# A change to a kernel

A Trainium2 kernel in raw Bass. Each change is traced through the code before it is run; then its result is given, and at the end why.

## The inputs

From the reference program:

~~~python
kernel_name = 'mk_xattn_ffn_d4_seqx_r4_135bb7'
~~~

The reference program's inputs, by name, type and shape:

~~~text
x: float32 [16, 112, 256]
ctx_1024: float32 [16, 375, 256]
mask_BxSxS2_bk1: bool [16, 112, 375]
mask_Bx1xS2_ik0: int32 [16, 1, 375]
L0_xattn_Wk: float32 [256, 256]
L0_xattn_bk: float32 [256]
L0_xattn_Wq: float32 [256, 256]
L0_xattn_bq: float32 [256]
L0_xattn_Wc: float32 [256, 256]
L0_xattn_bc: float32 [256]
L0_ffn_Wr: float32 [256, 8]
L0_ffn_W1: float32 [8, 256, 1024]
L0_ffn_b1: float32 [8, 1024]
L0_ffn_W2: float32 [8, 1024, 256]
L0_ffn_b2: float32 [8, 256]
L1_xattn_Wq: float32 [256, 16, 64]
L1_xattn_Wk: float32 [256, 16, 64]
L1_xattn_Wv: float32 [256, 16, 64]
L1_xattn_Wo: float32 [16, 64, 256]
L1_xattn_proj: float32 [128, 64]
L1_ffn_w1: float32 [8, 256, 128]
L1_ffn_b1: float32 [8, 128]
L1_ffn_w2: float32 [8, 128, 256]
L1_ffn_b2: float32 [8, 256]
L1_ffn_centroids: float32 [8, 256]
L1_ffn_w_route: float32 [8, 256]
L2_xattn_Wq: float32 [256, 1024]
L2_xattn_Wk: float32 [256, 1024]
L2_xattn_Wv: float32 [256, 1024]
L2_xattn_Wo: float32 [1024, 256]
L2_xattn_bo: float32 [256]
L2_ffn_rw1: float32 [256, 256]
L2_ffn_rb1: float32 [256]
L2_ffn_rw2: float32 [256, 8]
L2_ffn_rb2: float32 [8]
L2_ffn_ew1: float32 [8, 256, 512]
L2_ffn_eb1: float32 [8, 512]
L2_ffn_ew2: float32 [8, 512, 256]
L2_ffn_eb2: float32 [8, 256]
L3_xattn_Wq: float32 [256, 256]
L3_xattn_bq: float32 [256]
L3_xattn_Wk: float32 [256, 256]
L3_xattn_bk: float32 [256]
L3_xattn_Wv: float32 [256, 256]
L3_xattn_bv: float32 [256]
L3_xattn_Wo: float32 [256, 256]
L3_xattn_bo: float32 [256]
L3_ffn_Wg: float32 [256, 8]
L3_ffn_bg: float32 [8]
L3_ffn_W1: float32 [8, 256, 256]
L3_ffn_b1: float32 [8, 256]
L3_ffn_W2: float32 [8, 256, 256]
L3_ffn_b2: float32 [8, 256]
~~~

## The kernel

This version passes the check below. Parts that the changes do not touch are left out, as marked.

~~~python
from contextlib import ExitStack
import numpy as np
import concourse.bass as bass
from concourse import mybir
F32 = mybir.dt.float32
F16 = mybir.dt.float16
U32 = mybir.dt.uint32
ALU = mybir.AluOpType
ACT = mybir.ActivationFunctionType
AX = mybir.AxisListType
B, S, D = 16, 112, 256
SK, KT, KP = 375, 3, 125
DC = D // 128
# ... lines 14 to 21 left out
HI, LO = 0, 1
PARTS = ((LO, HI), (HI, LO), (HI, HI))
WS = 64.0
# ... lines 25 to 34 left out
    def sb(self, name, shape, dt=F32):
        return self.stack.enter_context(self.nc.sbuf_tensor(f"{self.tag}_{name}", shape, dt))
# ... lines 37 to 69 left out
def layernorm_phase(nc, tag, X, XT, ident, xn=None, fetch=None, prepare=None):
    HB = B // 2
    with ExitStack() as st:
# ... lines 73 to 81 left out
        stats_done, mv_done, std_done, rstd_done = (m.sem(n) for n in ("stats", "mv", "std", "rstd"))
        xn_done, turned, evacuated, eps_done = (m.sem(n) for n in ("xn", "turned", "evac", "eps"))
        with nc.Block() as block:
            if fetch is not None:
                @block.sync
                def _(sp):
                    fetch(sp)
            if prepare is not None:
                @block.gpsimd
                def _(pool):
                    prepare(pool)
            @block.vector
            def _(dve):
                def statistics(i):
                    for b in range(i * HB, (i + 1) * HB):
                        dve.bn_stats(stats[:, b, :], X[:, b, :]).then_inc(stats_done, 1)
                    dve.wait_ge(stats_done, (i + 1) * HB)
                    for b in range(i * HB, (i + 1) * HB):
                        dve.bn_aggr(mean_var[:, b, :], stats[:, b, :]).then_inc(mv_done, 1)
                def invert(i):
                    dve.wait_ge(std_done, i + 1)
                    dve.reciprocal(rstd[:, i * HB:(i + 1) * HB], std[:, i * HB:(i + 1) * HB]).then_inc(rstd_done, 1)
                def normalise(i):
                    dve.wait_ge(rstd_done, i + 1)
                    for b in range(i * HB, (i + 1) * HB):
                        dve.tensor_scalar(xn[:, b, :], X[:, b, :], mean_var[:, b, 0:1], rstd[:, b:b + 1],
                                          ALU.subtract, ALU.mult).then_inc(xn_done, 1)
                dve.memset(eps[:, :], LN_EPS).then_inc(eps_done, 1)
                statistics(0)
                statistics(1)
                invert(0)
                normalise(0)
                invert(1)
                normalise(1)
            @block.scalar
            def _(act):
                act.wait_ge(eps_done, 1)
                act.activation(warm[:, :], eps[:, :], ACT.Sqrt)
                for i in range(2):
                    act.wait_ge(mv_done, (i + 1) * HB)
                    act.activation(std[:, i * HB:(i + 1) * HB], mean_var[:, i * HB:(i + 1) * HB, 1], ACT.Sqrt,
                                   bias=eps[:, 0:1]).then_inc(std_done, 1)
                for g in range(G):
                    for c in range(DC):
                        act.wait_ge(turned, g * DC + c + 1)
                        act.copy(XT[:, c, g * GW:(g + 1) * GW], banks[g * DC + c][:, 0:GW]).then_inc(evacuated, 1)
                act.wait_ge(evacuated, G * DC)
            @block.tensor
            def _(pe):
                for g in range(G):
                    for c in range(DC):
                        for t in range(GT):
                            if c == 0:
                                pe.wait_ge(xn_done, g * GT + t + 1)
                            mm = pe.transpose(banks[g * DC + c][:, t * S:(t + 1) * S],
                                              xn[:, g * GT + t, c * 128:(c + 1) * 128], ident[0:S, 0:S])
                        mm.then_inc(turned, 1)
def attention_phase(nc, tag, X, XT, ident, ctxT, Wq, Wk, Wo, bo, bq=None, bk=None, Wv=None, bv=None,
                    ctx=None, scratch=None, hd=16, mask=None, mask_kind=None):
    C = H * hd // 128
    step = 32 if hd == 16 else 64
    HB = 128 // step
    NB = H // HB
    VW = H * hd
    VN = min(VW, 512)
    kv = [("q", c, 0) for c in range(C)] + [("k", c, 0) for c in range(C)]
    if Wv is not None:
        kv += [("v", j, n) for j in range(KT) for n in range(VW // VN)]
    NP = len(kv)
    scale = -float(hd) ** -0.5
    QK = 2 * C
    if hd == 16:
        NPASS, KH = 1, H // 2
        q_slots = [(0, 64 * r + 16 * i, r, 2, (HI, LO, HI)[i]) for r in range(2) for i in range(3)]
        k_slots = [(0, 64 * r + 16 * i, r, 2, (HI, HI, LO)[i]) for r in range(2) for i in range(3)]
    else:
        NPASS, KH = 2, H
# ... lines 159 to 165 stand in the diff
        wk = m.sb("wk", [128, DC, H * hd])
        wv = m.sb("wv", [128, DC, VW]) if Wv is not None else None
        wo = m.sb("wo", [128, NB, D])
        bqT = m.sb("bqT", [128, C]) if bq is not None else None
        bkT = m.sb("bkT", [128, C]) if bk is not None else None
        bv_bc = m.sb("bv_bc", [128, VW]) if bv is not None else None
        bo_bc = m.sb("bo_bc", [S, D])
        kc = m.sb("kc", [128, 2, DC, SK])
# ... lines 174 to 180 stand in the diff
        v = m.sb("v", [KP, 2, KT, VW])
        least = m.sb("least", [S, 2, H])
        total = m.sb("total", [S, 2, H])
        inv = m.sb("inv", [S, 2, H])
        if mask is not None:
            mask_raw = m.sb("mask_raw", [S, 2, SK], mask.dtype)
            mask_add = m.sb("mask_add", [S, 2, SK])
            masked = m.sb("masked", [S, 2, SK])
        weights_in, zeroed = m.sem("weights_in"), m.sem("zeroed")
        stack_in = [m.sem("stack_in0"), m.sem("stack_in1")]
        parts_made, parts_out, bias_scaled = (m.sem(n) for n in ("parts_made", "parts_out", "bias_scaled"))
        kc_in = [m.sem("kc_in0"), m.sem("kc_in1")]
        v_in = [m.sem("v_in0"), m.sem("v_in1")]
        mask_in = [m.sem("mask_in0"), m.sem("mask_in1")]
        mask_made = m.sem("mask_made")
        w_hi, w_split, kc_hi, kc_split = (m.sem(n) for n in ("w_hi", "w_split", "kc_hi", "kc_split"))
        projected, evacuated = m.sem("projected"), m.sem("evacuated")
        scored, least_done, exp_done, inv_done, P_done = (
            m.sem(n) for n in ("scored", "least", "exp", "inv", "P_done"))
        turned, PT_done, av_done, y_done, out_done, x_done = (
            m.sem(n) for n in ("turned", "PT_done", "av", "y", "out", "x_done"))
        sp_waited, pool_waited, dve_waited, biased = m.sem("sp_waited"), m.sem("pool_waited"), m.sem("dve_waited"), m.sem("biased")
        half = NB // 2
        n_weights = 4 + (Wv is not None) + (bq is not None) + (bk is not None) + (bv is not None)
        if hd == 16:
            n_weights += 3
        def bodies(eng, body):
            body(0, 0)
            with eng.Fori(0, (B - 4) // 2) as i:
                body(i * 2 + 1, 1)
                body(i * 2 + 2, 0)
            for b in range(B - 3, B):
                body(b, b % 2)
        first = lambda b: isinstance(b, int) and b == 0
        last = lambda b: isinstance(b, int) and b == B - 1
        PER = 2 if hd == 64 else 1
        QK_STEP, OUT_STEP = (H - QK // PER, 6) if hd == 64 else (10, 6)
        def units(b, h):
            n = QK + h - 1
            if QK <= n < NP and not last(b):
                return [(b + 1, n)]
            n = PER * (h - QK_STEP)
            if 0 <= n < QK and not (isinstance(b, int) and b >= B - 2):
                return [(b + 2, n + i) for i in range(PER)]
            return []
        def load_keys(sp, b, u):
            sp.dma_start(kc[:, u, :, :], ctxT[b].rearrange("(c p) s -> p c s", p=128)).then_inc(kc_in[u], 16)
        def load_rest(sp, b, u):
            if ctx is not None:
                if not (isinstance(b, int) and b < 2):
                    sp.wait_ge(av_done, H * (b - 1))
                sp.dma_start(v[:, u, :, :], ctx[b].rearrange("(j p) d -> p j d", p=KP)).then_inc(v_in[u], 16)
            if mask is not None:
                src = mask[b] if mask_kind == "per_query" else mask[b].to_broadcast([S, SK])
                sp.dma_start(mask_raw[:, u, :], src).then_inc(mask_in[u], 16)
        def fetch(sp):
            sp.dma_start(bo_bc[:, :], bo.unsqueeze(0).to_broadcast([S, D])).then_inc(weights_in, 16)
            sp.dma_start(wq[:, :, :], chunked(Wq)).then_inc(weights_in, 16)
            sp.dma_start(wk[:, :, :], chunked(Wk)).then_inc(weights_in, 16)
            if hd == 16:
                for a in range(4):
                    sp.wait_ge(zeroed, 1)
                    sp.dma_start(wo[32 * a:32 * a + 16, :, :],
                                 Wo.rearrange("(n a d) m -> a d n m", a=4, d=16)[a]).then_inc(weights_in, 16)
            else:
                sp.dma_start(wo[:, :, :], chunked(Wo)).then_inc(weights_in, 16)
            if Wv is not None:
                sp.dma_start(wv[:, :, :], chunked(Wv)).then_inc(weights_in, 16)
            if bq is not None:
                sp.dma_start(bqT[:, :], bq).then_inc(weights_in, 16)
            if bk is not None:
                sp.dma_start(bkT[:, :], bk).then_inc(weights_in, 16)
            if bv is not None:
                sp.dma_start(bv_bc[:, :], bv.unsqueeze(0).to_broadcast([128, VW])).then_inc(weights_in, 16)
            for b in range(2):
                load_keys(sp, b, b)
                load_rest(sp, b, b)
        def prepare(pool):
            if hd == 16:
# ... lines 260 to 264 left out
        PT = m.sb("PT", [KP, 2, KT, S])
        yT = m.sb("yT", [128, 2, NB, S])
        raw = m.sb("raw", [128, 2, SK])
        q_parts = m.sb("q_parts", [128, 2, C, S], F16)
        k_parts = m.sb("k_parts", [128, 2, C, SK], F16)
# ... lines 270 to 272 left out
        p_bank = [m.bank("p0"), m.bank("p1")]
        with nc.Block() as block:
            @block.sync
            def _(sp):
                def stack(b, u):
                    if not (isinstance(b, int) and b < 2):
                        sp.wait_ge(stack_in[u], 16 * NSLOT * (b // 2) if isinstance(b, int) else (b - u) * (8 * NSLOT))
                        sp.sem_inc(sp_waited, 1)
                    sp.wait_ge(parts_made, QK * (b + 1))
                    rows = lambda d: d[u].rearrange("n (c p) s -> p n c s", p=128)
                    for part in range(2):
                        sp.dma_start(rows(q_dram)[:, part], q_parts[:, part, :, :]).then_inc(parts_out, 16)
                        sp.dma_start(rows(k_dram)[:, part], k_parts[:, part, :, :]).then_inc(parts_out, 16)
                    sp.wait_ge(parts_out, (b + 1) * 64)
                    sp.sem_inc(sp_waited, 1)
                    if not (isinstance(b, int) and b < 2):
                        sp.wait_ge(scored, H * (b - 1))
                    elif hd == 16:
                        sp.wait_ge(zeroed, 3)
                    for dram, out, slots in ((q_dram, q, q_slots), (k_dram, k, k_slots)):
                        heads = dram[u].rearrange("n (h d) s -> n d h s", d=hd)
                        for n, p0, h0, by, part in slots:
                            if out is q:
                                dst = q[p0:p0 + hd, u, n, h0::by, :]
                            else:
                                dst = k[p0:p0 + hd, u, :, :]
                            sp.dma_start(dst, heads[part][:, h0::by, :]).then_inc(stack_in[u], 16)
                def body(b, u):
                    if split:
                        sp.wait_ge(kc_split, b - 1)
                    else:
                        sp.wait_ge(projected, NP * (b - 1))
                    sp.sem_inc(sp_waited, 1)
                    load_keys(sp, b, u)
                    stack(b - 1, 1 - u)
                    if mask is not None:
                        sp.wait_ge(mask_made, b - 1)
                        sp.sem_inc(sp_waited, 1)
                    load_rest(sp, b, u)
                stack(0, 0)
                body(2, 0)
                body(3, 1)
                with sp.Fori(2, B // 2) as i:
                    body(i * 2, 0)
                    body(i * 2 + 1, 1)
                stack(B - 1, 1)
            @block.gpsimd
            def _(pool):
                def part(b, n):
                    kind, c, _ = kv[n]
                    width, parts = (S, q_parts) if kind == "q" else (SK, k_parts)
                    pool.wait_ge(evacuated, NP * b + n + 1)
                    pool.tensor_tensor(parts[:, LO, c, :], raw[:, n % 2, 0:width], parts[:, HI, c, :],
                                       ALU.subtract).then_inc(parts_made, 1)
                def scale_P(b, u, h):
                    pool.wait_ge(inv_done, H * b + h + 1)
                    pool.sem_inc(pool_waited, 1)
                    pool.tensor_scalar(P[:, h % 4, :], P[:, h % 4, :], inv[:, u, h:h + 1], 1.0,
                                       ALU.mult, ALU.mult).then_inc(P_done, 1)
                def low(b, u):
                    pool.wait_ge(kc_hi, b + 1)
                    pool.tensor_tensor(kc16[:, u, LO, :, :], kc[:, u, :, :], kc16[:, u, HI, :, :],
                                       ALU.subtract).then_inc(kc_split, 1)
                def body(b, u):
                    for h in range(H):
                        if h == QK_STEP - 2 and split and not (isinstance(b, int) and b >= B - 2):
                            low(b + 2, u)
                        if h == 12:
                            pool.tensor_tensor(X[:, b, :], X[:, b, :], bo_bc[:, :], ALU.add).then_inc(biased, 1)
                        if h < H - 2:
                            scale_P(b, u, h + 2)
                        elif not last(b):
                            scale_P(b + 1, 1 - u, h + 2 - H)
                        if h > 0:
                            for b2, n in units(b, h - 1):
                                if n < QK:
                                    part(b2, n)
                        elif not first(b):
                            for b2, n in units(b - 1, H - 1):
                                if n < QK:
                                    part(b2, n)
                pool.wait_ge(weights_in, 16 * n_weights)
                if split:
                    low(0, 0)
                if bq is not None:
                    pool.tensor_scalar(bqT[:, :], bqT[:, :], scale, None, ALU.mult).then_inc(bias_scaled, 1)
                for n in range(QK):
                    part(0, n)
                if split:
                    low(1, 1)
                for n in range(QK):
                    part(1, n)
                scale_P(0, 0, 0)
                scale_P(0, 0, 1)
                bodies(pool, body)
            @block.scalar
            def _(act):
                def evacuate(b, u, n):
                    kind, c, w = kv[n]
                    act.wait_ge(projected, NP * b + n + 1)
                    src = p_bank[n % 2]
                    if kind != "v":
                        if not (first(b) and n < 2):
                            act.wait_ge(parts_made, QK * b + n - 1)
                        width, by = (S, scale) if kind == "q" else (SK, 1.0 / WS if split else 1.0)
                        bias = bqT if kind == "q" else bkT
                        if n == 0 and not first(b):
                            act.wait_ge(parts_out, b * 64)
                        parts = q_parts if kind == "q" else k_parts
                        for dst in (parts[:, HI, c, :], raw[:, n % 2, 0:width]):
                            if bias is not None:
                                mv = act.activation(dst, src[:, 0:width], ACT.Identity, bias=bias[:, c:c + 1], scale=by)
                            else:
                                mv = act.mul(dst, src[:, 0:width], by)
                        mv.then_inc(evacuated, 1)
                    elif bv is None:
                        if not (isinstance(b, int) and b < 2):
                            act.wait_ge(av_done, H * (b - 1))
                        act.mul(v[:, u, c, w * VN:(w + 1) * VN], src[0:KP, 0:VN], 1.0 / WS).then_inc(evacuated, 1)
                def high(b, u):
                    act.wait_ge(kc_in[u], 16 * (b // 2) + 16 if isinstance(b, int) else (b - u) * 8 + 16)
                    if not (isinstance(b, int) and b < 2):
                        act.wait_ge(projected, NP * (b - 1))
                    act.copy(kc16[:, u, HI, :, :], kc[:, u, :, :]).then_inc(kc_hi, 1)
                def exp(b, u, h):
                    act.wait_ge(least_done, H * b + h + 1)
                    if not (first(b) and h < 4):
                        act.wait_ge(turned, H * b + h - 3)
                    src = s_bank[h % 2][0:S, 0:SK] if mask is None else masked[:, h % 2, :]
                    act.activation(P[:, h % 4, :], src, ACT.Exp, bias=least[:, u, h:h + 1], scale=-1.0,
                                   accum_out=total[:, u, h:h + 1]).then_inc(exp_done, 1)
                def take_y(b, u, hf):
                    act.wait_ge(av_done, H * b + 8 * hf + 8)
                    if not (first(b) or (isinstance(b, int) and b == 1)) and hf == 0:
                        act.wait_ge(out_done, b - 1)
                    act.copy(yT[:, u, hf * half:(hf + 1) * half, :],
                             y_bank[hf][:, 0:half * S].rearrange("p (n s) -> p n s", n=half)).then_inc(y_done, 1)
                def body(b, u):
                    for h in range(H):
                        if h == QK_STEP - 2 and split and not (isinstance(b, int) and b >= B - 2):
                            high(b + 2, u)
                        if h < H - 3:
                            exp(b, u, h + 3)
                        elif not last(b):
                            exp(b + 1, 1 - u, h + 3 - H)
                        for b2, n in units(b, h):
                            if not (kv[n][0] == "v" and bv is not None):
                                evacuate(b2, 1 - u if n >= QK else u, n)
                        if h == 1 and not first(b):
                            take_y(b - 1, 1 - u, 1)
                        if h == 9:
                            take_y(b, u, 0)
                if bq is not None:
                    act.wait_ge(bias_scaled, 1)
                act.wait_ge(weights_in, 16 * n_weights)
# ... lines 428 to 434 stand in the diff
                if split:
                    high(1, 1)
                for n in range(QK):
                    evacuate(1, 1, n)
                for h in range(3):
                    exp(0, 0, h)
                bodies(act, body)
                take_y(B - 1, 1, 1)
            @block.vector
            def _(dve):
                def make_mask(b, u):
                    dve.wait_ge(mask_in[u], 16 * (b // 2) + 16 if isinstance(b, int) else (b - u) * 8 + 16)
                    if mask_kind == "per_query":
                        dve.tensor_scalar(mask_add[:, u, :], mask_raw[:, u, :], BIG, None, ALU.mult).then_inc(mask_made, 1)
                    else:
                        dve.tensor_scalar(mask_add[:, u, :], mask_raw[:, u, :], 0, BIG, ALU.is_equal,
                                          ALU.mult).then_inc(mask_made, 1)
                def value_bias(b, u, n):
                    _, j, w = kv[n]
# ... lines 454 to 461 stand in the diff
                        dve.tensor_reduce(least[:, u, h:h + 1], s_bank[h % 2][0:S, 0:SK], AX.X,
                                          ALU.min).then_inc(least_done, 1)
                        return
                    if h == 0:
                        dve.wait_ge(mask_made, b + 1)
                    if not (first(b) and h < 2):
                        dve.wait_ge(exp_done, H * b + h - 1)
                    dve.sem_inc(dve_waited, 1)
                    dve.tensor_tensor_reduce(masked[:, h % 2, :], s_bank[h % 2][0:S, 0:SK], mask_add[:, u, :], 1.0,
                                             3e38, ALU.add, ALU.min, least[:, u, h:h + 1]).then_inc(least_done, 1)
                def invert(b, u, h):
                    dve.wait_ge(exp_done, H * b + h + 1)
                    dve.reciprocal(inv[:, u, h:h + 1], total[:, u, h:h + 1]).then_inc(inv_done, 1)
                def take_PT(b, u, h):
                    dve.wait_ge(turned, H * b + h + 1)
                    if not (first(b) and h < 2):
                        dve.wait_ge(av_done, H * b + h - 1)
                    dve.tensor_copy(PT[:, h % 2, :, :],
                                    t_bank[h % 2][0:KP, 0:KT * S].rearrange("p (j s) -> p j s", j=KT)).then_inc(PT_done, 1)
                def add_out(b, u):
                    dve.wait_ge(out_done, b + 1)
                    dve.wait_ge(biased, b + 1)
                    dve.tensor_tensor(X[:, b, :], p_bank[1][0:S, 0:D], X[:, b, :], ALU.add).then_inc(x_done, 1)
                def body(b, u):
                    for h in range(H):
                        if mask is not None and h == 2 and not last(b):
                            make_mask(b + 1, 1 - u)
                        if h < H - 3:
                            least_of(b, u, h + 3)
                        elif not last(b):
                            least_of(b + 1, 1 - u, h + 3 - H)
                        if h < H - 2:
                            invert(b, u, h + 2)
                        elif not last(b):
                            invert(b + 1, 1 - u, h + 2 - H)
                        for b2, n in units(b, h):
                            if kv[n][0] == "v" and bv is not None:
                                value_bias(b2, 1 - u, n)
                        take_PT(b, u, h)
                        if h == OUT_STEP + 1 and not first(b):
                            add_out(b - 1, 1 - u)
                dve.memset(y_bank[0][:, :], 0.0).then_inc(x_done, 1)
# ... lines 504 to 510 stand in the diff
                if mask is not None:
                    make_mask(0, 0)
                for n in range(NP):
                    if kv[n][0] == "v" and bv is not None:
                        value_bias(0, 0, n)
                for h in range(3):
                    least_of(0, 0, h)
                invert(0, 0, 0)
                invert(0, 0, 1)
                bodies(dve, body)
                add_out(B - 1, 1)
                dve.wait_ge(x_done, 2 + B)
            @block.tensor
            def _(pe):
                def project(b, u, n):
                    kind, c, w = kv[n]
                    out = p_bank[n % 2]
                    if n == 0:
                        pe.wait_ge(kc_in[u], 16 * (b // 2) + 16 if isinstance(b, int) else (b - u) * 8 + 16)
                        if not first(b):
                            pe.wait_ge(evacuated, NP * b)
                        if not first(b) and not (isinstance(b, int) and b == 1):
                            pe.wait_ge(x_done, b)
                    elif kind == "v" and bv is not None and kv[n - 1][0] == "k":
                        pe.wait_ge(evacuated, NP * b + n)
                    elif n >= 2:
                        pe.wait_ge(evacuated, NP * b + n - 1)
                    if split and kind != "q":
                        pe.wait_ge(w_split, 1 + (kind == "v"))
                        pe.wait_ge(kc_split, b + 1)
                        n_mm = 0
                        for x, z in PARTS:
                            for i in range(DC):
                                flags = dict(start=n_mm == 0, stop=n_mm == len(PARTS) * DC - 1)
                                if kind == "k":
                                    mm = pe.matmul(out[:, 0:SK], wk16[:, z, i, c * 128:(c + 1) * 128],
                                                   kc16[:, u, x, i, :], **flags)
                                else:
                                    mm = pe.matmul(out[0:KP, 0:VN], kc16[:, u, x, i, c * KP:(c + 1) * KP],
                                                   wv16[:, z, i, w * VN:(w + 1) * VN], **flags)
                                n_mm += 1
                        mm.then_inc(projected, 1)
                        return
                    for i in range(DC):
                        if kind == "q":
                            mm = pe.matmul(out[:, 0:S], wq[:, i, c * 128:(c + 1) * 128],
                                           XT[:, i, bass.ds(b * S, S)], start=i == 0, stop=i == DC - 1)
                        elif kind == "k":
                            mm = pe.matmul(out[:, 0:SK], wk[:, i, c * 128:(c + 1) * 128], kc[:, u, i, :],
                                           start=i == 0, stop=i == DC - 1)
                        else:
                            mm = pe.matmul(out[0:KP, 0:VN], kc[:, u, i, c * KP:(c + 1) * KP],
                                           wv[:, i, w * VN:(w + 1) * VN], start=i == 0, stop=i == DC - 1)
                    mm.then_inc(projected, 1)
                def score(b, u, h):
                    if h == 0:
                        pe.wait_ge(stack_in[u], 16 * NSLOT * (b // 2 + 1) if isinstance(b, int) else (b - u + 2) * (8 * NSLOT))
                    if not (first(b) and h < 2):
                        pe.wait_ge(exp_done if mask is None else least_done, H * b + h - 1)
                    for n in range(NPASS):
                        mm = pe.matmul(s_bank[h % 2][0:S, 0:SK], q[:, u, NPASS - 1 - n, h, :], k[:, u, h * KH // H, :],
                                       start=n == 0, stop=n == NPASS - 1)
                    mm.then_inc(scored, 1)
                def turn(b, u, h):
                    pe.wait_ge(P_done, H * b + h + 1)
                    if not (first(b) and h < 2):
                        pe.wait_ge(PT_done, H * b + h - 1)
                    for j in range(KT):
                        mm = pe.transpose(t_bank[h % 2][0:KP, j * S:(j + 1) * S],
                                          P[:, h % 4, j * KP:(j + 1) * KP], ident[0:S, 0:S])
                    mm.then_inc(turned, 1)
                def weigh(b, u, h):
                    pe.wait_ge(PT_done, H * b + h + 1)
                    if h == 0:
                        pe.wait_ge(evacuated, NP * (b + 1))
                    if h == 0 and ctx is not None:
# ... lines 587 to 590 left out
                    for j in range(KT):
                        mm = pe.matmul(y_bank[h // 8][p0:p0 + hd, blk * S:(blk + 1) * S],
                                       v[:, u, j, h * hd:(h + 1) * hd], PT[:, h % 2, j, :],
                                       start=j == 0, stop=j == KT - 1)
                    mm.then_inc(av_done, 1)
                def out_product(b, u):
# ... lines 597 to 599 left out
                    else:
                        pe.wait_ge(evacuated, NP * B if isinstance(b, int) and b == B - 2 else NP * (b + 3))
                    for n in range(NB):
                        mm = pe.matmul(p_bank[1][0:S, 0:D], yT[:, u, n, :], wo[:, n, :], start=n == 0, stop=n == NB - 1)
# ... lines 604 to 633 left out
def linear_attention_phase(nc, tag, X, XT, ident, ctxT, WqT, WkT, projT, Wv, Wo):
    DH, M, EPS = 64, 128, 1e-3
# ... lines 636 to 638 left out
    VN = H * DH // 512
    VC = DH + 1
    units = [("k", j, n) for j in range(KT) for n in range(KN)] + \
            [("v", j, n) for j in range(KT) for n in range(VN)] + [("q", g, 0) for g in range(H // 4)]
    NU, NK, NV = len(units), KT * KN, KT * VN
    with ExitStack() as st:
        m = Mem(nc, st, tag)
        wkf = m.sb("wkf", [128, 2, DC, H * M], F16)
        wv16 = m.sb("wv16", [128, 2, DC, H * DH], F16)
        wqf = m.sb("wqf", [128, 2, DC, H * M], F16)
        XT16 = m.sb("XT16", [128, 2, DC, B * S], F16)
        wv = m.sb("wv", [128, DC, H * DH])
        wo = m.sb("wo", [128, NPAIR, D])
        kc = m.sb("kc", [128, 2, DC, SK])
        kc16 = m.sb("kc16", [128, 2, 2, DC, SK], F16)
# ... lines 654 to 667 left out
        with ExitStack() as st2:
# ... lines 669 to 671 left out
            def fetch(sp):
# ... lines 673 to 677 left out
                sp.dma_start(wv[:, :, :], chunked(Wv)).then_inc(weights_in, 16)
# ... lines 679 to 687 left out
            with nc.Block() as block:
                @block.gpsimd
                def _(pool):
                    pool.wait_ge(x_hi, 1)
                    pool.tensor_tensor(XT16[:, LO, :, :], XT[:, :, :], XT16[:, HI, :, :], ALU.subtract).then_inc(x_split, 1)
# ... lines 693 to 707 left out
                def _(act):
                    act.copy(XT16[:, HI, :, :], XT[:, :, :]).then_inc(x_hi, 1)
                    n = 0
                    for w in range(2):
                        for pr in range(NPAIR):
                            for c in range(DC):
                                act.wait_ge(folded, n + 1)
                                cols = slice(pr * 2 * M, (pr + 1) * 2 * M)
                                act.mul((wkf, wqf)[w][:, HI, c, cols], u_bank[n % 4][:, 0:2 * M],
                                        RATIO * WS).then_inc(fold_evac, 1)
                                n += 1
                    act.wait_ge(weights_in, 32)
                    act.mul(wv16[:, HI, :, :], wv[:, :, :], WS).then_inc(fold_evac, 1)
                    act.wait_ge(fold_evac, n + 1)
                @block.vector
                def _(dve):
                    n = 0
                    for wf in (wkf, wqf):
                        for pr in range(NPAIR):
                            for c in range(DC):
                                dve.wait_ge(fold_evac, n + 1)
                                cols = slice(pr * 2 * M, (pr + 1) * 2 * M)
                                dve.scalar_tensor_tensor(wf[:, LO, c, cols], u_bank[n % 4][:, 0:2 * M], RATIO * WS,
                                                         wf[:, HI, c, cols], ALU.mult, ALU.subtract).then_inc(fold_low, 1)
                                n += 1
                    dve.wait_ge(fold_evac, n + 1)
                    dve.scalar_tensor_tensor(wv16[:, LO, :, :], wv[:, :, :], WS, wv16[:, HI, :, :], ALU.mult,
                                             ALU.subtract).then_inc(wv_split, 1)
        kp = m.sb("kp", [KP, 4, 512])
        kp16 = m.sb("kp16", [KP, 2, KT, H * M], F16)
        v16 = m.sb("v16", [KP, 2, KT, H, VC], F16)
# ... lines 739 to 747 left out
        with nc.Block() as block:
# ... lines 749 to 757 left out
            def _(pool):
                pool.memset(v16[:, HI, :, :, DH:VC], 1.0).then_inc(ones_made, 1)
                pool.memset(v16[:, LO, :, :, DH:VC], 0.0).then_inc(ones_made, 1)
                def low(b, u):
                    pool.wait_ge(kc_hi, b + 1)
                    pool.tensor_tensor(kc16[:, u, LO, :, :], kc[:, u, :, :], kc16[:, u, HI, :, :],
                                       ALU.subtract).then_inc(kc_split, 1)
                def feature_low(b, u, n):
                    _, j, w = units[n]
                    pool.wait_ge(k_hi, NK * b + n + 1)
                    pool.tensor_tensor(kp16[:, LO, j, w * 512:(w + 1) * 512], kp[:, n % 4, :],
                                       kp16[:, HI, j, w * 512:(w + 1) * 512],
# ... lines 770 to 778 left out
            def _(act):
                def high(b, u):
# ... lines 781 to 783 left out
                    act.copy(kc16[:, u, HI, :, :], kc[:, u, :, :]).then_inc(kc_hi, 1)
                def body(b, u):
                    if not last(b):
                        high(b + 1, 1 - u)
                    for n in range(NK):
# ... lines 789 to 792 left out
                        act.copy(kp16[:, HI, j, w * 512:(w + 1) * 512], kp[:, n % 4, :]).then_inc(k_hi, 1)
                    for n in range(NK, NK + NV):
                        _, j, w = units[n]
                        act.wait_ge(unit_done, NU * b + n + 1)
                        act.mul(v16[:, HI, j, w * 8:(w + 1) * 8, 0:DH],
                                u_bank[(u * NU + n) % 4][0:KP, 0:512].rearrange("p (h d) -> p h d", d=DH),
                                1.0 / WS).then_inc(v_evac, 1)
# ... lines 800 to 806 left out
            def _(dve):
                def take(b, u, n, dst, rows, cols, sem, ws=1.0):
# ... lines 809 to 811 left out
                    dve.tensor_scalar(dst, u_bank[(u * NU + n) % 4][0:rows, 0:cols], 0.0, EPS * ws, ALU.max,
                                      ALU.add).then_inc(sem, 1)
                def divide(b, u, hf):
# ... lines 815 to 819 left out
                    dve.tensor_tensor(attT[:, 4 * hf:4 * hf + 4, :], num_bank[:, 0:4 * S].rearrange("p (n s) -> p n s", s=S),
                                      rden[:, :].rearrange("p (n s) -> p n s", s=S), ALU.mult).then_inc(att_done, 1)
                def add_out(b):
                    dve.wait_ge(out_done, b + 1)
                    dve.tensor_tensor(X[:, b, :], num_bank[0:S, 0:D], X[:, b, :], ALU.add).then_inc(x_done, 1)
                def body(b, u):
                    for n in range(NK):
# ... lines 827 to 829 left out
                        take(b, u, n, kp[:, n % 4, :], KP, 512, k_evac, WS)
                    if not first(b):
                        divide(b - 1, 1 - u, 1)
                    for n in range(NK, NK + NV):
                        _, j, w = units[n]
                        dve.wait_ge(v_evac, NV * b + n - NK + 1)
                        dve.scalar_tensor_tensor(v16[:, LO, j, w * 8:(w + 1) * 8, 0:DH],
                                                 u_bank[(u * NU + n) % 4][0:KP, 0:512].rearrange("p (h d) -> p h d", d=DH),
                                                 1.0 / WS, v16[:, HI, j, w * 8:(w + 1) * 8, 0:DH], ALU.mult,
# ... lines 839 to 841 left out
                    for g in range(H // 4):
                        take(b, u, NK + NV + g, qp[:, u, 4 * g:4 * g + 4, :].rearrange("p n s -> p (n s)"),
                             128, 4 * S, q_evac, WS)
# ... lines 845 to 850 left out
            def _(pe):
                def evacuated(b, n):
# ... lines 853 to 861 left out
                def unit(b, u, n):
# ... lines 863 to 865 left out
                    if not (first(b) and n < 4):
                        evacuated(b, n - 4)
# ... lines 868 to 878 left out
                    else:
                        wt = wkf if kind == "k" else wv16
                        n_mm = 0
                        for a, z in PARTS:
                            for c in range(DC):
                                mm = pe.matmul(out[0:KP, 0:512], kc16[:, u, a, c, j * KP:(j + 1) * KP],
# ... lines 885 to 949 left out
def router_phase(nc, tag, X, XT, gates, ident, iota8, kind, b2, Wr=None, bias=None, cent=None,
                 rw1=None, rb1=None, hots=None, weights=None, xn=None, add_xn=False):
    LW = 2 * E if kind == "cos" else E
    with ExitStack() as st:
# ... lines 954 to 1009 left out
        with nc.Block() as block:
            if add_xn:
                @block.gpsimd
                def _(pool):
                    for t in range(B):
                        pool.tensor_tensor(X[:, t, :], X[:, t, :], xn[:, t, :], ALU.add).then_inc(added, 1)
# ... lines 1016 to 1100 left out
            def _(dve):
# ... lines 1102 to 1110 left out
                if kind == "cos":
                    dve.tensor_tensor_reduce(cjunk[:, :], cn[:, :], cn[:, :], 1.0, 0.0, ALU.mult, ALU.add,
# ... lines 1113 to 1116 left out
                    dve.tensor_scalar(cn[:, :], cn[:, :], cstat[:, 2:3], None, ALU.mult).then_inc(c_scaled, 1)
# ... lines 1118 to 1126 left out
                if kind == "cos":
                    step(dve.tensor_copy(grouped(both[:, :, :]), tokens[:, :, :, 0:LW]))
                    step(dve.tensor_tensor(logits[:, :, :], both[:, :, 0:E], wide(xstat[:, 2, :].unsqueeze(2)), ALU.mult))
                    step(dve.tensor_tensor(logits[:, :, :], logits[:, :, :], both[:, :, E:LW], ALU.add))
                elif bias is not None:
                    step(dve.tensor_tensor(grouped(logits[:, :, :]), tokens[:, :, :, 0:E],
                                           bias_bc[:, :].unsqueeze(1).unsqueeze(1).to_broadcast([S, G, GT, E]), ALU.add))
# ... lines 1134 to 1140 left out
                else:
# ... lines 1142 to 1147 left out
                    if kind == "two":
                        step(dve.tensor_tensor(hot2[:, :, :], lane, wide(wheref[:, :, 1:2]), ALU.is_equal))
                        step(dve.tensor_tensor(hot[:, :, :], hot1[:, :, :], hot2[:, :, :], ALU.add))
# ... lines 1151 to 1155 left out
                else:
                    dve.tensor_tensor(ex[:, :, :], logits[:, :, :], wide(best[:, :, 0:1]), ALU.subtract).then_inc(sub_done, 1)
                    dve.wait_ge(exp_done, 1)
                    if kind != "prob":
                        step(dve.tensor_tensor(ex[:, :, :], ex[:, :, :], hot[:, :, :], ALU.mult))
                    step(dve.tensor_reduce(total[:, :], ex[:, :, :], AX.X, ALU.add))
                    step(dve.reciprocal(total[:, :], total[:, :]))
                    dve.tensor_tensor(out, (hot if kind == "prob" else ex)[:, :, :], wide(total[:, :].unsqueeze(2)),
                                      ALU.mult).then_inc(gates_done, 1)
                if weights is not None:
                    dve.wait_ge(gates_done, 1)
                    for n, w in enumerate(weights):
                        step(dve.tensor_tensor(ex[:, :, :], out, (hot1, hot2)[n][:, :, :], ALU.mult))
                        step(dve.tensor_reduce(w[:, :], ex[:, :, :], AX.X, ALU.add))
                    return
                base = B if kind == "cos" else 0
                for t in range(B):
                    dve.wait_ge(out_done, base + t + 1)
                    dve.tensor_tensor(X[:, t, :], ob[t % 2][0:S, 0:D], X[:, t, :], ALU.add).then_inc(x_done, 1)
                dve.wait_ge(x_done, B)
def ffn_phase(nc, tag, X, XT, gates, W1, b1, W2, F, func):
# ... lines 1177 to 1179 left out
    with ExitStack() as st:
# ... lines 1181 to 1194 left out
        with nc.Block() as block:
# ... lines 1196 to 1268 left out
            def _(dve):
                def body(i):
                    for s in range(SG):
                        u, g = divmod(s, G)
                        for t in range(GT):
# ... lines 1274 to 1277 left out
                            dve.scalar_tensor_tensor(out=X[:, b, :], in0=o_bank[t][0:S, 0:D],
                                                     scalar=gates[:, :, :].rearrange("s e b -> s (e b)")[:, bass.ds((i * 2 + u) * B + b, 1)],
                                                     in1=X[:, b, :], op0=ALU.mult, op1=ALU.add).then_inc(x_done, 1)
                turns(dve, body)
                dve.wait_ge(x_done, E * B)
def dispatch_phase(nc, tag, X, gates, b2, ident, xn, hots, slots, tile_expert, xg, cleared, TS):
    K = len(hots)
    JMAX = B * S // TS
    with ExitStack() as st:
        m = Mem(nc, st, tag)
        before = m.sb("before", [S, S])
# ... lines 1289 to 1311 left out
        with nc.Block() as block:
# ... lines 1313 to 1360 left out
            def _(dve):
# ... lines 1362 to 1368 left out
                else:
                    dve.tensor_tensor(hot[:, :, :], hots[0][:, :, :], hots[1][:, :, :], ALU.add).then_inc(hot_done, 1)
# ... lines 1371 to 1374 left out
                for b in range(B):
                    step(dve.tensor_tensor(cum[:, b + 1, :], cum[:, b, :], tot[:, b, :], ALU.add))
# ... lines 1377 to 1379 left out
                step(dve.tensor_reduce(tiles[:, :], filled[:, :, :], AX.X, ALU.add))
                for e in range(E):
                    step(dve.tensor_tensor(start[:, e + 1:e + 2], start[:, e:e + 1], tiles[:, e:e + 1], ALU.add))
                step(dve.tensor_scalar(start_row[:, :], start[:, 0:E], float(TS), None, ALU.mult))
                step(dve.tensor_tensor(row[:, :, :], prefix_bank[0:S, 0:B * E].rearrange("s (b e) -> s b e", e=E),
                                       cum[:, 0:B, :], ALU.add))
                step(dve.tensor_tensor(row[:, :, :], row[:, :, :],
                                       start_row[:, :].unsqueeze(1).to_broadcast([S, B, E]), ALU.add))
                for k in range(K):
                    step(dve.tensor_tensor(picked[:, :, :], row[:, :, :], hots[k][:, :, :], ALU.mult))
                    step(dve.tensor_reduce(slotf[:, :], picked[:, :, :], AX.X, ALU.add))
# ... lines 1391 to 1394 left out
                step(dve.tensor_reduce(expert[:, :], passed[:, :, :], AX.X, ALU.add))
                step(dve.tensor_scalar(expert[:, :], expert[:, :], float(E - 1), None, ALU.min))
                step(dve.tensor_copy(tile_expert[:, :], expert[0:1, :]))
                for t in range(B):
                    dve.wait_ge(out_done, t + 1)
                    dve.tensor_tensor(X[:, t, :], ob[t % 2][0:S, 0:D], X[:, t, :], ALU.add).then_inc(x_done, 1)
# ... lines 1401 to 1527 left out
def combine_phase(nc, tag, X, yg, slots, weights):
    K = len(slots)
    with ExitStack() as st:
# ... lines 1531 to 1534 left out
        with nc.Block() as block:
# ... lines 1536 to 1545 left out
            def _(dve):
                for n in range(K * B):
# ... lines 1548 to 1551 left out
                    dve.scalar_tensor_tensor(out=X[:, b, :], in0=got[:, n, :], scalar=weights[k][:, b:b + 1],
                                             in1=X[:, b, :], op0=ALU.mult, op1=ALU.add).then_inc(x_done, 1)
# ... lines 1554 to 1564 left out
def build(nc, a, out, stop=8):
    with ExitStack() as st:
# ... lines 1567 to 1576 left out
        def scratch(hd):
            return [nc.dram_tensor(f"{n}_parts{hd}", (2, 2, H * hd, w), F16, kind="Internal").ap()
# ... lines 1579 to 1597 left out
        def sub0():
            attention_phase(nc, "a0", X, XT, ident, a["ctxT"], a["L0_WqT"], a["L0_WkT"], a["L0_WcT"], a["L0_xattn_bc"],
                            bq=a["L0_bq"], bk=a["L0_bk"], ctx=a["ctx_1024"], scratch=scratch16, hd=16)
# ... lines 1601 to 1610 left out
        def sub4():
            attention_phase(nc, "a4", X, XT, ident, a["ctxT"], a["L2_xattn_Wq"], a["L2_xattn_Wk"],
                            a["L2_xattn_Wo"], a["L2_xattn_bo"], Wv=a["L2_xattn_Wv"], scratch=scratch64, hd=64,
# ... lines 1614 to 1617 left out
        def sub6():
            attention_phase(nc, "a6", X, XT, ident, a["ctxT"], a["L3_xattn_Wq"], a["L3_xattn_Wk"],
                            a["L3_xattn_Wo"], a["L3_xattn_bo"], bq=a["L3_bq"], bk=a["L3_bk"], Wv=a["L3_xattn_Wv"],
                            bv=a["L3_xattn_bv"], scratch=scratch16, hd=16, mask=a["mask_Bx1xS2_ik0"], mask_kind="per_key")
# ... lines 1622 to 1661 left out
~~~

## The check

Each version is built for the chip and then run in the instruction-level simulator with its race detector on. The run must end, and the outputs must be finite and agree with the reference within bounds. A version can fail by a data race, a semaphore race, a deadlock, NaN or inf, wrong values, a read of memory that it has not written, or a refusal by the build. The simulator fills memory that was never written with NaN and refuses most reads of bytes that still belong to an earlier tile.

## Change 1, to the kernel above

~~~diff
--- before.py
+++ after.py
@@ -159,7 +159,7 @@
         q_slots = [(n, 64 * i, 0, 1, (HI, LO)[n]) for n in range(2) for i in range(2)]
         k_slots = [(0, 64 * i, 0, 1, (HI, LO)[i]) for i in range(2)]
     NSLOT = len(q_slots) + len(k_slots)
-    split = hd == 64
+    split = True
     with ExitStack() as st:
         m = Mem(nc, st, tag)
         wq = m.sb("wq", [128, DC, H * hd])
@@ -174,7 +174,7 @@
         if split:
             kc16 = m.sb("kc16", [128, 2, 2, DC, SK], F16)
             wk16 = m.sb("wk16", [128, 2, DC, H * hd], F16)
-            wv16 = m.sb("wv16", [128, 2, DC, VW], F16)
+            wv16 = m.sb("wv16", [128, 2, DC, VW], F16) if Wv is not None else None
         q = m.sb("q", [128, 2, NPASS, H, S], F16)
         k = m.sb("k", [128, 2, KH, SK], F16)
         q_dram, k_dram = scratch
@@ -428,7 +428,8 @@
                 if split:
                     high(0, 0)
                     act.mul(wk16[:, HI, :, :], wk[:, :, :], WS).then_inc(w_hi, 1)
-                    act.mul(wv16[:, HI, :, :], wv[:, :, :], WS).then_inc(w_hi, 1)
+                    if Wv is not None:
+                        act.mul(wv16[:, HI, :, :], wv[:, :, :], WS).then_inc(w_hi, 1)
                 for n in range(NP):
                     if not (kv[n][0] == "v" and bv is not None):
                         evacuate(0, 0, n)
@@ -454,8 +455,8 @@
                     dve.wait_ge(projected, NP * b + n + 1)
                     if not (isinstance(b, int) and b < 2):
                         dve.wait_ge(av_done, H * (b - 1))
-                    dve.tensor_tensor(v[:, u, j, w * VN:(w + 1) * VN], p_bank[n % 2][0:KP, 0:VN],
-                                      bv_bc[0:KP, w * VN:(w + 1) * VN], ALU.add).then_inc(evacuated, 1)
+                    dve.scalar_tensor_tensor(v[:, u, j, w * VN:(w + 1) * VN], p_bank[n % 2][0:KP, 0:VN], 1.0 / WS,
+                                             bv_bc[0:KP, w * VN:(w + 1) * VN], ALU.mult, ALU.add).then_inc(evacuated, 1)
                 def least_of(b, u, h):
                     dve.wait_ge(scored, H * b + h + 1)
                     if mask is None:
@@ -504,7 +505,7 @@
                 dve.memset(y_bank[1][:, :], 0.0).then_inc(x_done, 1)
                 if split:
                     dve.wait_ge(weights_in, 16 * n_weights)
-                    for n, (w, w16) in enumerate(((wk, wk16), (wv, wv16))):
+                    for n, (w, w16) in enumerate(((wk, wk16), (wv, wv16))[0:1 + (Wv is not None)]):
                         dve.wait_ge(w_hi, n + 1)
                         dve.scalar_tensor_tensor(w16[:, LO, :, :], w[:, :, :], WS, w16[:, HI, :, :], ALU.mult,
                                                  ALU.subtract).then_inc(w_split, 1)
~~~

### Trace

1. Hunks in order.
 - `split = True` instead of `hd == 64`: every `if split` branch now also runs for the hd=16 calls (a0, a6). It touches `kc16`, `wk16`, `wv16`, `kc_hi`, `kc_split`, `w_hi`, `w_split`, the k/v projections into `p_bank` and the key evacuation scale.
 - `wv16` is allocated only if `Wv is not None`.
 - The scalar queue writes `wv16[:, HI]` and makes the second `w_hi` increment only with `Wv`.
 - `value_bias` changes `tensor_tensor` to `scalar_tensor_tensor` with `1.0 / WS`, from `p_bank[n % 2]` into `v`, still incrementing `evacuated`.
 - The vector low-part loop is cut to `[0:1 + (Wv is not None)]`, touching `w_split`.

2. Shapes for hd=16, with H=16 (H - QK_STEP and the 16-head loops fit it). H*hd = 256, C = 2, QK = 4, VW = VN = 256. a0 has no `Wv`, so NP = 4. a6 has `Wv`, so NP = 4 + 3 = 7.

3. Is there space? `kc16` takes 2·2·2·375·2 = 6000 B per partition, and `wk16` and `wv16` take 2·2·256·2 = 2048 B each. Growth is at most 10096 B. The hd=64 call already holds `wk16` and `wv16` at 8192 B each, `k` at 24000 B and `v` at 24576 B, against 12000 B and 6144 B here. a6's masks add 9000 B. The hd=16 call stays well below the hd=64 one.

4. Is the scaling right? `wk16` holds WS·wk as high plus low, so the bank holds 64·k. `evacuate` takes `by = 1.0 / WS if split else 1.0` with `scale=by`, and ScalarE computes func(scale·in + bias), so the key is k + bk. The query uses unsplit `wq` and `by = scale`, with `bqT` multiplied by the same scale. For a6 values, in0·(1/64) + bv is what the new instruction computes. All three agree.

5. Operands of the new `value_bias`: one PSUM tensor input, one SBUF input and an fp32 SBUF output, all starting at partition 0. The Trainium skill's PSUM page allows at most one PSUM tensor input for VectorE, so this is legal. The argument order (out, in0, scalar, in1, op0, op1) matches `dve.scalar_tensor_tensor(w16[:, LO...], w, WS, w16[:, HI...], ...)`.

6. With `Wv` None (a0), does anything still wait for a second weight split? `pe.wait_ge(w_split, 1 + (kind == "v"))` gives 1 for k, and `kv` contains no "v". The vector loop runs n = 0 only, waits `w_hi` 1 and increments `w_split` once. Neither count falls short, and `wv16` is never indexed.

7. New cross-queue waits at the start of a0. Written out per queue, with bq given (`bq=a["L0_bq"]`):
 - gpsimd: `pool.wait_ge(weights_in, 16 * n_weights)`, then `if split: low(0, 0)`, then `pool.tensor_scalar(bqT...).then_inc(bias_scaled, 1)`.
 - `low(0, 0)` begins with `pool.wait_ge(kc_hi, b + 1)`, that is `kc_hi >= 1`.
 - scalar: `if bq is not None: act.wait_ge(bias_scaled, 1)`, then `act.wait_ge(weights_in, ...)`, then `if split: high(0, 0)`.
 - `high(0, 0)` ends with `.then_inc(kc_hi, 1)`.
 Question: who can make the first move?

8. Weights arrive first. In a0, n_weights = 4 + 0 + 1 + 1 + 0 + 3 = 9. The fetch makes bo, wq, wk, four wo pieces, bq and bk, which is 9 DMAs, so `weights_in` reaches 144. The gpsimd queue passes its first wait and stops at `kc_hi >= 1` with `kc_hi` = 0. The scalar queue stands at `bias_scaled >= 1` with `bias_scaled` = 0.

9. Does another line increment either one? `kc_hi` is incremented only in `high`, a scalar function whose first call follows the `bias_scaled` wait. `bias_scaled` is incremented only by the gpsimd `tensor_scalar` after `low(0, 0)`. Each queue has its own program counter and follows its program through waits, so neither can skip ahead. The scalar engine's printed lines before the wait are only function definitions. The left-out lines in `prepare` (among 260 to 264) belong to the phase before this block and follow `if hd == 16`, with `zeroed` as the semaphore that `fetch` waits for; no printed line gives them `kc_hi`. The cycle is closed.

10. Why did the earlier version not meet it? With hd=16, `split` was False, so gpsimd went straight to scaling `bqT`. The hd=64 call a4 shows no `bq` on its printed lines (one argument line is left out), and a deadlock there would have failed the passing version. So split and `bq` together are new in a0 and a6.

11. Consequences in the other queues. PE projects q (n = 0, 1), then k needs `w_split` 1 and `kc_split` 1; `w_hi` follows `high(0, 0)` on the scalar queue, so neither arrives. The vector queue stops at `w_hi >= 1`. Sync's `stack(0, 0)` stops at `parts_made >= 4`. Nothing breaks the cycle.

12. Remaining places, steady state. `high(b + 2, u)` and `low(b + 2, u)` run at h = 8, and the first projection of b+2 is at h = 10. `high` waits `projected >= NP * (b + 1)`; in a6 the value units of b+1 run at h = 1..3 of body b, so that count is met. `load_keys` waits `kc_split >= b - 1`, which protects `kc[u]` from overwrite. `high`'s `projected` wait protects `kc16[u]` too. These would hold if reached.

13. Could another failure come first? No operand examined is refused, and no new access is unordered before the stop. The phase a0 is the first attention phase and both waits are static. The forecast is that execution stops in a0's prologue on every schedule, with gpsimd waiting for `kc_hi` and scalar waiting for `bias_scaled`; a6 has the same cycle, but later.

Verdict before the run: it deadlocks (chance of passing: 2 in 100).

### Result

The version deadlocked.

~~~text
DeadlockException: Deadlock detected!
simulate(): machine quiescent with 28 timeline(s) still parked — deadlock:
  core 0 I-1544: parked on SemWait { wait: SyncWait { sync_type: semaphore, id: 116, ant_name: Some("a0_w_hi"), wait_mode: sem_ge_imm, wait_value: Some(1), wait_reg: None }, receive_overhead_ns: 7 }
  core 0 I-2352: parked on SemWait { wait: SyncWait { sync_type: semaphore, id: 121, ant_name: Some("a0_evacuated"), wait_mode: sem_ge_imm, wait_value: Some(1), wait_reg: None }, receive_overhead_ns: 12 }
  core 0 I-291: parked on SemWait { wait: SyncWait { sync_type: semaphore, id: 106, ant_name: Some("a0_parts_made"), wait_mode: sem_ge_imm, wait_value: Some(4), wait_reg: None }, receive_overhead_ns: 0 }
[cut]
~~~

## Trying a fix

Steps 7 to 9 found the fault. The message's a0_w_hi 1, a0_evacuated 1 and a0_parts_made 4 are downstream waits; the cut text shows neither kc_hi nor bias_scaled. The repair must increment bias_scaled before gpsimd waits for kc_hi, also in a6.

~~~diff
--- before.py
+++ after.py
@@ -353,8 +353,8 @@
                                     part(b2, n)
                 pool.wait_ge(weights_in, 16 * n_weights)
+                if bq is not None:
+                    pool.tensor_scalar(bqT[:, :], bqT[:, :], scale, None, ALU.mult).then_inc(bias_scaled, 1)
                 if split:
                     low(0, 0)
-                if bq is not None:
-                    pool.tensor_scalar(bqT[:, :], bqT[:, :], scale, None, ALU.mult).then_inc(bias_scaled, 1)
                 for n in range(QK):
                     part(0, n)
~~~

The bias scaling needs only `weights_in`, so gpsimd releases the scalar queue, which reaches `high(0, 0)` and frees `low(0, 0)`. All counts stay as they were. The risk is a second fault in the hd=16 steady state that the early stop hid, in the left-out PE order or in accuracy; the printed waits for `kc_in`, `projected` and `kc_split` close at every batch, and space is smaller than in a4. Chance of passing: 88 in 100.

The patched version passed the check.

The run confirms that the new order cures the deadlock and that no further fault shows in the check; the patched version was not run on a chip. The whole change is kept. The order added is small: `low(0, 0)` now follows the `bqT` scaling, for which the scalar queue already waited before `high(0, 0)`. The same lines serve `a0` and `a6`. The scalar wait on `bias_scaled` could instead be moved behind `high(0, 0)`, so the sentence above that the repair must increment `bias_scaled` before gpsimd waits for `kc_hi` is too strict; that other order was not run.

## Why change 1 failed

The rule comes from the code: a queue does not pass its own unmet wait. The Trainium skill's architecture page gives each engine its own instruction stream synchronized only through semaphores, so a chip would hang too (not run). Before the change the order was harmless at hd 16, because `split = hd == 64` skipped both `low` and `high`.

The trace in hindsight. The forecast was right, and by the real cause. Steps 7 to 9 decided it, and their counts hold on recount. Step 11 is false in "then k needs `w_split` 1 and `kc_split` 1" as the place where PE stops: at n = 2 `pe.wait_ge(evacuated, NP * b + n - 1)` comes first with value 1. Its vector and sync stops match the message. Step 10 on `a4` rests partly on a left-out argument line, and step 9 leans on the left-out lines of `prepare`. The patched version settles the doubts on space, operands, `w_split` counts and the steady state for the check only.

To carry over. When a flag turns on a branch for calls that also take another optional branch, write out each queue's prologue with both on, and check that no wait on one queue precedes an increment that another queue needs, directly or through further queues, before that wait can be met.
